# A change to a kernel

A Trainium2 kernel in raw Bass. Each change is traced through the code before it is run; then its result is given, and at the end why.

## The inputs

The reference program's inputs, by name, type and shape:

~~~text
x: float32 [64, 64, 256]
ctx_1024: float32 [64, 256, 256]
mask_BxS2_bf0: bool [64, 256]
L0_xattn_Wq: float32 [256, 256]
L0_xattn_bq: float32 [256]
L0_xattn_Wk: float32 [256, 256]
L0_xattn_bk: float32 [256]
L0_xattn_Wv: float32 [256, 256]
L0_xattn_bv: float32 [256]
L0_xattn_Wo: float32 [256, 256]
L0_xattn_bo: float32 [256]
L0_attn_Wq: float32 [256, 128]
L0_attn_Wk: float32 [256, 128]
L0_attn_Wg1: float32 [256, 16]
L0_attn_Wg2: float32 [16, 128]
L0_attn_Wv: float32 [256, 256]
L0_attn_Wg: float32 [256, 256]
L0_attn_bg: float32 [256]
L0_attn_Wo: float32 [256, 256]
L0_ffn_shared_gate: float32 [256, 704]
L0_ffn_shared_up: float32 [256, 704]
L0_ffn_shared_down: float32 [704, 256]
L0_ffn_routed_gate: float32 [7, 256, 704]
L0_ffn_routed_up: float32 [7, 256, 704]
L0_ffn_routed_down: float32 [7, 704, 256]
L0_ffn_Wr: float32 [256, 7]
L0_ffn_routing_bias: float32 [7]
~~~

## The kernel

This version passes the check below. Parts that the changes do not touch are left out, as marked.

~~~python
from contextlib import ExitStack
import numpy as np
import concourse.bass as bass
from concourse import mybir
ALU = mybir.AluOpType
ACT = mybir.ActivationFunctionType
AX = mybir.AxisListType
F32 = mybir.dt.float32
BF16 = mybir.dt.bfloat16
F16 = mybir.dt.float16
I32 = mybir.dt.int32
U32 = mybir.dt.uint32
U8 = mybir.dt.uint8
P = 128
D = 256
DK = D // P
NB, SQ, SK = 64, 64, 256
# ... lines 18 to 24 left out
HID = 704
HT = (HID + P - 1) // P
HR = HID - (HT - 1) * P
HH = HID // 2
NE, TOPK = 7, 2
NTILE = NB * SQ // P
R = 2 * P
NHALF = (NB * SQ * TOPK + NE * (P - 1)) // P
NMIX = (NE + 1) // 2
NFULL = NHALF // 2 - NMIX
NSLOT = NFULL + NMIX
NEXP = NFULL + 2 * NMIX
NT = NTILE * P // R + NSLOT
EW_UP, EW_DOWN = DK * 2 * HID, HT * D
EW = EW_UP + EW_DOWN
EARLY = 1
LAST = 6
NROWS = 3
WORK = 9140
FIRST = NTILE * P // R - LAST
MID = FIRST + NSLOT
CHUNKS = [(0, 2 * HID), (2 * HID, 4 * HID), (EW_UP, EW_UP + HT * D // 2), (EW_UP + HT * D // 2, EW)]
NCHUNK = len(CHUNKS)
HALF = HT * R // 2
GROUP = 4
W_SCALE = 2.0 ** 6
NEG = -(2.0 ** 127)
CONST = {}
_at = 0
for _name, _n in (("ident", P), ("hidden", SK), ("cosq", HC), ("sinq", HC),
                  ("par", 2), ("head4", 4), ("gla", NCH * CH), ("upper", P), ("eps", 1), ("lnscale", 1),
                  ("one", 1), ("tile", NEXP), ("desc", NE), ("iota", P), ("rowid", TOPK), ("spare", 2),
                  ("tnum", NTILE)):
# ... lines 58 to 61 left out
def constants():
    c = np.zeros((P, NCONST + TABLE_WORDS), np.float32)
    p = np.arange(P)
    def put(name, a):
        lo, hi = CONST[name]
        c[:, lo:hi] = np.broadcast_to(np.asarray(a, np.float32).reshape(-1, hi - lo), (P, hi - lo))
# ... lines 68 to 81 left out
    put("gla", (np.arange(SQ)[None, :] >= (p % SQ)[:, None]) * (1.0 / W_SCALE ** 2))
# ... lines 83 to 89 left out
    put("rowid", p[:, None] * NTILE + NB * SQ * np.arange(TOPK)[None, :])
    put("spare", TOPK * NB * SQ + 1 + p[:, None] + P * np.arange(2)[None, :])
    put("tnum", 1 + np.arange(NTILE)[None, :])
    ck, sk = rope(np.arange(SK), 1.0 / W_SCALE)
# ... lines 94 to 98 left out
    before = (t[:, None] < CH * np.arange(NCH)[None, :])[:, :, None] * 1.0 - (t[:, None] <= t[None, :])[:, None, :]
    to_key = np.einsum("bd,sci->bscdi", np.eye(2), before).reshape(P, NCH * P)
    sums = np.concatenate([to_query, to_key], 1).astype(np.float16)
    c[:, NCONST + 2 * SK:] = sums.view(np.float32)
# ... lines 103 to 113 left out
def wait(eng, sem, value):
    if isinstance(value, int) and value <= 0:
        return
    eng.wait_ge(sem, value)
# ... lines 118 to 122 left out
def program(nc, stack, x, ctx_in, pad, xWq, xbq, xWk, xWv, xWo, xbo, gWq, gWk, gWg1, gWg2, gWv,
# ... lines 124 to 128 left out
    token_in = nc.dram_tensor("token_in", [NTILE * P, D], F32, kind="Internal").ap()
    choice_out = nc.dram_tensor("choice_out", [TOPK * NTILE * P + 2 * P, D], F32, kind="Internal").ap()
    experts = sb("experts", [P, 1 + NE, EW])
    x2_all = sb("x2_all", [P, NTILE, D])
    cst = sb("cst", [P, NCONST])
    logits = sb("logits", [P, NTILE, NE])
    work = sb("work", [P, WORK])
    arenas = [[experts[:, EARLY:, :].rearrange("p e n -> p (e n)"), 0, (1 + NE - EARLY) * EW],
              [work[:, :], 0, WORK]]
    def place(n, which=None):
# ... lines 139 to 143 left out
    def const(name):
        lo, hi = CONST[name]
        return cst[:, lo:hi]
# ... lines 147 to 149 left out
    probs_t = [[place(8 * P).bitcast(F16).rearrange("p (m n) -> p m n", n=P) for _ in range(2)] for _ in range(2)]
# ... lines 151 to 153 left out
    def halves(k, n):
        return [place(k * n // 2).bitcast(F16).rearrange("p (k n) -> p k n", k=k) for _ in range(2)]
# ... lines 156 to 171 left out
    x_in = [place(D) for _ in range(3)]
    x_res = place(D)
    pad_in = [place(2 * SK // 4).bitcast(U8).rearrange("p (b j) -> p b j", b=2) for _ in range(2)]
    masks = [place(2 * SK // 2).bitcast(BF16).rearrange("p (b j) -> p b j", b=2) for _ in range(2)]
    ctx_rows = place(4 * D).rearrange("p (t n) -> p t n", t=4)
    ctx_s = place(4 * D).bitcast(F16).rearrange("p (a t n) -> p a t n", a=2, t=4)
    k_cos_t = [place(2 * SK) for _ in range(2)]
    k_sin_t = [place(2 * SK) for _ in range(2)]
    k_t = [place(2 * SK).rearrange("p (b j) -> p b j", b=2) for _ in range(2)]
# ... lines 181 to 186 left out
    probs = [place(8 * SK).rearrange("p (s j) -> p s j", s=8) for _ in range(2)]
    probs_s = [[place(4 * SK).bitcast(F16).rearrange("p (a n) -> p a n", a=2) for _ in range(2)] for _ in range(2)]
    v_s = [[h.rearrange("p t (h c) -> p t h c", h=8) for h in halves(4, 8 * VC)] for _ in range(2)]
    heads_out = [place(8 * HC).rearrange("p (h c) -> p h c", h=8) for _ in range(2)]
    heads_t = place(2 * 2 * SQ).rearrange("p (a b i) -> p a b i", a=2, b=2)
    neg_max = [place(8) for _ in range(2)]
    row_inv = [place(8) for _ in range(2)]
    x1 = [place(D) for _ in range(2)]
    x1n = place(D)
    x1n_s = place(D).bitcast(F16).rearrange("p (a n) -> p a n", a=2)
    g_v = [place(D) for _ in range(2)]
# ... lines 198 to 203 left out
    log_gate_s = [place(P // 2).bitcast(F16) for _ in range(2)]
# ... lines 205 to 215 left out
    x2n = [place(D) for _ in range(2)]
# ... lines 217 to 222 left out
    shared_raw = x2_all[:, NTILE - EW // D:, :].rearrange("p t d -> p (t d)")
# ... lines 224 to 226 left out
    stats = [place(10) for _ in range(3)]
    warena = [0]
    def place2(n):
        warena[0] += n
        assert warena[0] <= WORK
        return work[:, warena[0] - n:warena[0]]
    e_rows = place2(2 * D).rearrange("p (a d) -> p a d", a=2)
    e_rows_t = [place2(2 * DK * R // 2).bitcast(F16).rearrange("p (m n) -> p m n", n=R) for _ in range(NROWS)]
    e_silu = place2(HALF)
    e_hid = place2(HALF)
    e_hid_s = [place2(HT * R // 2).bitcast(F16).rearrange("p (c n) -> p c n", c=HT) for _ in range(2)]
    e_y = place2(2 * D).rearrange("p (a d) -> p a d", a=2)
    w_raw = [place2(2 * HID) for _ in range(2)] + \
        [experts[:, NE - 1, k * 2 * HID:(k + 1) * 2 * HID] for k in range(3)] + \
        [experts[:, NE, k * 2 * HID:(k + 1) * 2 * HID] for k in range(2)]
    w_tok = place2(TOPK * NTILE).rearrange("p (c t) -> p c t", c=TOPK)
    row_out, row_in = (place2(2 * NSLOT) for _ in range(2))
    tile_e = place2(FIRST + NEXP).bitcast(I32)
    experts_h = experts[:, :, :].bitcast(F16)
    results = experts[:, 1:, :].rearrange("p e n -> p (e n)")[:, 0:TOPK * NTILE * D]\
        .rearrange("p (c t d) -> p c t d", c=TOPK, t=NTILE)
    spread = experts[:, 3:6, :].rearrange("p e n -> p (e n)")
    n_lane, n_tile = TOPK * NTILE * P // 2, TOPK * NTILE * 2 * NSLOT
    lane_hot = spread[:, 0:n_lane].bitcast(F16).rearrange("p (c t l) -> p c t l", c=TOPK, t=NTILE)
    half_hot = spread[:, n_lane:n_lane + n_tile].bitcast(F16)\
        .rearrange("p (c t v j) -> p c t v j", c=TOPK, t=NTILE, v=2)
    rt = [0]
    def place3(n):
        rt[0] += n
        assert rt[0] <= EW
        return experts[:, NE, rt[0] - n:rt[0]]
    L = NTILE * NE
    te = lambda a: a.rearrange("p (t e) -> p t e", e=NE)
    et = lambda a: a.rearrange("p (e t) -> p e t", e=NE)
    r_z, r_e, r_p, r_c, r_eq = (te(place3(L)) for _ in range(5))
    r_oh = [te(place3(L)) for _ in range(TOPK)]
# ... lines 263 to 265 left out
    r_m = place3(6 * NTILE).rearrange("p (k t) -> p k t", k=6)
# ... lines 267 to 269 left out
    r_ni, r_oi = (place3(NE).bitcast(I32) for _ in range(2))
    r_t = place3(NEXP * NE).rearrange("p (j e) -> p j e", e=NE)
    r_tf = place3(NEXP)
    r_to, r_tm = (place3(2 * NMIX) for _ in range(2))
    r_bias = place3(NE)
    r_ones = place3(P)
    ct = lambda a: a.rearrange("p (c t) -> p c t", c=TOPK)
    r_slot, r_lane, r_half = (ct(place3(TOPK * NTILE)) for _ in range(3))
    r_lane_i, r_half_i = (ct(place3(TOPK * NTILE).bitcast(I32)) for _ in range(2))
    r_found = place3(2 * 2 * NSLOT).rearrange("p (v j) -> p v j", v=2)
    r_none, r_row = (place3(2 * NSLOT) for _ in range(2))
    ps = stack.enter_context(nc.psum_tensor("ps", [P, 8, 512], F32))
    ps_flat = ps[:, :, :].rearrange("p b n -> p (b n)")
    bank_ta, bank_tb, bank_ma, bank_mb = (ps[:, k, :] for k in range(4, 8))
    S = {}
    for name in """
        add_x1_done add_x2_done chunk_hi_ready chunk_lo_ready cleared consts_loaded ctx_high_done ctx_low_done
        decay_abs_done decay_log_done decay_low_done down_done exps0_0_done exps0_2_done exps1_done fill_ready
# ... lines 288 to 290 left out
        hid_lo_ready hid_ready k_add_done k_cos_done k_sin_done key_exp_done kv_high kv_loaded kv_split
        lane_hot_ready last_store load_ctx_done log_decay_done logits_copy_done logits_done max0_done max1_done
# ... lines 293 to 296 left out
        slots_read split_x2n_done start_loaded start_mm start_ready sum_decay_done sum_step table_ready
# ... lines 298 to 301 left out
        x2n_copy_done x_norm_done x_rstd_done x_stats_done xn_copy_done y_ready y_stored
    """.split():
        S[name] = sem(name)
# ... lines 305 to 309 left out
    group_loaded = [sem(f"group_loaded{k}") for k in range(NTILE // GROUP)]
# ... lines 311 to 313 left out
    out_tiles = out.rearrange("(q b) s d -> q (b s) d", b=2)
    token_in_t = token_in.rearrange("(p t) d -> t p d", p=P)
    tokens = token_in.bitcast(F16).rearrange("(p t a) d -> t a p d", a=2, p=P)
    choices = choice_out[0:TOPK * NTILE * P, :].rearrange("(c p t) d -> p c t d", c=TOPK, p=P)
# ... lines 318 to 324 left out
    def _(sp):
        sp.dma_start(cst[:, :], consts_in[:, 0:NCONST]).then_inc(S["consts_loaded"], 16)
        def load_x(p):
            wait(sp, S["residual_done"], p - 2)
# ... lines 329 to 335 left out
        def turn_ctx(p):
            sp.wait_ge(S["ctx_low_done"], p + 1)
            wait(sp, S["proj_v1_done"], p)
# ... lines 339 to 390 left out
        def load_chunk(n):
            wait(sp, S["chunk_lo_ready"], CHUNK_AFTER[n] + 1)
            if CHUNK_PLACE[n] >= 5:
                sp.wait_ge(S["table_ready"], 1)
            e, c = n // NCHUNK, n % NCHUNK
            raw, done = w_raw[CHUNK_PLACE[n]], chunk_loaded[CHUNK_SEM[n]]
            if c < DK:
                sp.dma_start(raw[:, 0:HID], rgate[e, c * P:(c + 1) * P, :]).then_inc(done, 16)
                sp.dma_start(raw[:, HID:HID + HR], rup[e, c * P:(c + 1) * P, HID - HR:]).then_inc(done, 16)
                sp.dma_start(raw[:, HID + HR:2 * HID], rup[e, c * P:(c + 1) * P, 0:HID - HR]).then_inc(done, 16)
            else:
                k = HT // 2
                lo, hi = (c - DK) * k * P, min((c - DK + 1) * k * P, HID)
                full = (hi - lo) // P
                sp.dma_start(raw[:, 0:full * D].rearrange("p (c n) -> p c n", n=D),
                              rdown[e, lo:lo + full * P, :].rearrange("(c p) n -> p c n", p=P)).then_inc(done, 16)
                if full < k:
                    for at in (0, HR):
                        sp.dma_start(raw[at:at + HR, full * D:k * D], rdown[e, lo + full * P:hi, :])\
                            .then_inc(done, 16)
        def turn_rows(t, rows):
            wait(sp, S["up_done"], 2 * (t - NROWS) + 2)
            apart(sp)
            for a in range(2):
                sp.dma_start_transpose(e_rows_t[t % NROWS][:, :, a * P:(a + 1) * P], rows[a]).then_inc(rows_turned[t % NROWS], 16)
        def turn_tokens(t, pair):
            turn_rows(t, [tokens[pair, a] for a in range(2)])
        def turn_gathered(t):
            sp.wait_ge(S["slots_loaded"], (t - FIRST + 1) * 32)
            turn_rows(t, [e_rows[:, a, :].bitcast(F16) for a in range(2)])
        sp.dma_start(r_bias, rbias.partition_broadcast(P)).then_inc(S["consts_loaded"], 16)
        turn_tokens(0, 0)
        sp.wait_ge(S["cleared"], 1)
        for n in range(5):
            load_chunk(n)
        for t in range(1, NROWS):
            turn_tokens(t, t)
        for t in range(FIRST):
            for n in chunks_of(t):
                for m in range(5, NCHUNK * NE):
                    if max(m - 4, CHUNK_AFTER[m] + 1) == n:
                        load_chunk(m)
            if t + NROWS < FIRST:
                turn_tokens(t + NROWS, t + NROWS)
        for t in range(FIRST, MID):
            turn_gathered(t)
        for t in range(MID, NT):
# ... lines 438 to 449 stand in the diff
        pool.wait_ge(S["consts_loaded"], 16)
        for k in range(2):
            ins = nc.gpsimd.tensor_tensor(ident_2[:, k * SQ:(k + 1) * SQ], ident[:, 0:SQ], ident[:, SQ:P], ALU.add)
        ins.then_inc(S["fill_ready"], 1)
        def load_shared():
            w, s = shared_raw, S["shared_loaded"]
            up = w[:, 0:EW_UP].rearrange("p (k c n) -> p k c n", k=DK, c=2)
            down = w[:, EW_UP:].rearrange("p (c n) -> p c n", c=HT)
            main = (HT - 1) * P
            pool.dma_start(up[:, :, 0, :], sgate.rearrange("(k p) n -> p k n", p=P)).then_inc(s, 16)
            pool.dma_start(up[:, :, 1, 0:HR], sup.rearrange("(k p) n -> p k n", p=P)[:, :, main:]).then_inc(s, 16)
            pool.dma_start(up[:, :, 1, HR:], sup.rearrange("(k p) n -> p k n", p=P)[:, :, 0:main]).then_inc(s, 16)
            pool.dma_start(down[:, 0:HT - 1, :], sdown[0:main, :].rearrange("(c p) n -> p c n", p=P)).then_inc(s, 16)
            for at in (0, HR):
                pool.dma_start(down[at:at + HR, HT - 1, :], sdown[main:, :]).then_inc(s, 16)
        def g_qheads(p):
            pool.wait_ge(S["g_queries_done"], p + 1)
            nc.gpsimd.tensor_tensor(q_heads.rearrange("p b c h t -> p (b c) h t"), bc(qs_t.rearrange("p (m t) -> p m t", t=CH), 2, 4),
                                    bc(bc(const("head4"), 1, 2 * NCH), 3, CH), ALU.mult).then_inc(S["g_qheads_done"], 1)
        def k_add0(p):
            pool.wait_ge(S["k_cos_done"], 2 * p + 2)
            nc.gpsimd.tensor_tensor(k_t[0].rearrange("p b j -> p (b j)"), k_cos_t[0], k_sin_t[0], ALU.add)\
                .then_inc(S["k_add_done"], 1)
        def k_add1(p):
            pool.wait_ge(S["k_sin_done"], 2 * p + 1)
            nc.gpsimd.tensor_tensor(k_t[1].rearrange("p b j -> p (b j)"), k_cos_t[1], k_sin_t[1], ALU.add)\
                .then_inc(S["k_add_done"], 1)
        def x1n_low(p):
            pool.wait_ge(S["x1n_high_done"], p + 1)
            nc.gpsimd.tensor_tensor(x1n_s[:, 1, :], x1n, x1n_s[:, 0, :], ALU.subtract).then_inc(S["x1n_low_done"], 1)
        def residual(p):
            nc.gpsimd.tensor_tensor(x_res, x_in[p % 3], b_o, ALU.add).then_inc(S["residual_done"], 1)
        def rope_q(p):
            pool.wait_ge(S["q_bias_done"], p + 1)
            sin = const("sinq").rearrange("p (i e) -> p i e", e=2)
            src = q_nat.rearrange("p (h i e) -> p h i e", h=H, e=2)
            dst = q_swap.rearrange("p (h i e) -> p h i e", h=H, e=2)
            for e in range(2):
                ins = nc.gpsimd.tensor_tensor(dst[:, :, :, e], src[:, :, :, 1 - e], bc(sin[:, :, e], 1, H), ALU.mult)
            ins.then_inc(S["rope_q_done"], 1)
        def ctx_low(p):
            pool.wait_ge(S["ctx_high_done"], p + 1)
            nc.gpsimd.tensor_tensor(ctx_s[:, 1], ctx_rows, ctx_s[:, 0], ALU.subtract).then_inc(S["ctx_low_done"], 1)
# ... lines 493 to 516 left out
        def x2_norm(p):
            pool.wait_ge(S["x2_rstd_done"], 2 * p + 2)
            apart(pool)
            nc.gpsimd.tensor_scalar(x2n[p % 2], x2_all[:, p, :], stats[2][:, 6:7], stats[2][:, 9:10], ALU.subtract, ALU.mult)\
# ... lines 521 to 554 left out
        def scatter(t):
            pool.wait_ge(S["y_ready"], t + 1)
# ... lines 557 to 563 left out
        for t in range(FIRST, MID):
# ... lines 565 to 567 left out
        for t in range(MID - 3, MID):
            scatter(t)
        pool.wait_ge(S["y_stored"], 32 * NSLOT)
        pool.wait_ge(S["down_done"], MID)
        for m in range(NTILE // GROUP):
            tiles = slice(m * GROUP, (m + 1) * GROUP)
            pool.dma_start(results[:, :, tiles, :], choices[:, :, tiles, :]).then_inc(group_loaded[m], 16)
        for m in range(2 * FIRST // GROUP):
            tiles = slice(m * GROUP, (m + 1) * GROUP)
            pool.wait_ge(S["sum_step"], TOPK * (m + 1))
            pool.dma_start(out_tiles[tiles].rearrange("t p d -> p t d"), x2_all[:, tiles, :])\
                .then_inc(S["first_stored"], 16)
    @block.tensor
    def _(pe):
# ... lines 582 to 586 left out
        def product(bank, lhs, rhs, done, last=True):
# ... lines 588 to 591 left out
        def split_product(bank, lhs, rhs, done, last=True):
# ... lines 593 to 598 left out
        def blocks(halves, lo=None, hi=None):
            return [[h[:, k, lo:hi] for k in range(h.shape[1])] for h in halves]
        def scores(p, b, done):
            for r in range(4):
                half = slice(SQ * (r % 2), SQ * (r % 2) + SQ)
                pe.matmul(ps[:, r, :].rearrange("p (g j) -> p g j", g=2), ident_2[half, :],
                          bc(masks[p % 2][half, b, :], 1, 2), start=True, stop=False)
            for g in range(2):
                for r in range(4):
                    rows = slice(32 * r, 32 * r + 32)
                    ins = pe.matmul(ps[:, r, g * SK:(g + 1) * SK], q_t[rows, g, b, :, :].rearrange("p a i -> p (a i)"),
                                    k_t[g][rows, b, :], start=False, stop=(g == 1))
# ... lines 611 to 626 left out
        def g_products(done):
            for c in range(NCH):
                for b in range(2):
                    for r in range(4):
                        q = slice(32 * r, 32 * r + 32)
# ... lines 632 to 634 left out
        def g_weigh(values, bank, done):
            for h in range(H):
                for b in range(2):
                    rows = slice(SQ * b, SQ * b + SQ)
                    ins = pe.matmul(bank[rows, h * GV:(h + 1) * GV],
                                    a_t[rows, h // 4, h % 4, :, :].rearrange("p c t -> p (c t)"),
                                    values[rows, h * GV:(h + 1) * GV], start=True, stop=True)
            ins.then_inc(done, 1)
        def proj_k00(p):
            wait(pe, S["decay_abs_done"], 2 * p - 2)
            if p == 1:
                wait(pe, S["v_lo1_done"], p)
# ... lines 647 to 649 left out
        def proj_k01(p):
            pe.wait_ge(S["turn_ctx_done"], 16 * (p + 1))
            wait(pe, S["add_x1_done"], p - 1)
# ... lines 653 to 659 left out
        def proj_k11(p):
            wait(pe, S["exps1_done"], 4 * p - 2)
# ... lines 662 to 664 left out
        def proj_v0(p):
            wait(pe, S["g_copy_done"], p - 2)
# ... lines 667 to 671 left out
        def proj_v1(p):
            wait(pe, S["normalise0_done"], 2 * p)
# ... lines 674 to 676 left out
        def turn_xn(p):
            pe.wait_ge(S["x_norm_done"], p + 1)
            if 1 <= p <= 2:
                wait(pe, S["v_lo0_done"], p)
# ... lines 681 to 689 left out
        def scores0(p):
            pe.wait_ge(S["k_add_done"], 2 * p + 2)
            pe.wait_ge(S["q_heads_done"], p + 1)
            wait(pe, S["g_mask_done"], 4 * p - 4)
# ... lines 694 to 703 left out
        def weigh1(p):
            pe.wait_ge(S["turn_p10_done"], 16 * (p + 1))
            pe.wait_ge(S["turn_p11_done"], 16 * (p + 1))
            wait(pe, S["gate_silu_done"], p)
# ... lines 708 to 727 left out
        def sum_decay(p):
            pe.wait_ge(S["decay_low_done"], p + 1)
            wait(pe, S["gn_copy_done"], p)
# ... lines 731 to 750 left out
        def g_scores(p):
            pe.wait_ge(S["g_keys_done"], p + 1)
            pe.wait_ge(S["g_qheads_done"], p + 1)
            wait(pe, S["x2n_copy_done"], p - 1)
# ... lines 755 to 826 left out
        def columns(out, t, k, es, at):
            n = R // len(es)
            for r, e in enumerate(es):
                for kk in range(DK):
                    for a, b in ((0, 0), (0, 1), (1, 0)):
                        lo = a * EW + 2 * kk * HID + at
                        ins = pe.matmul(out[:, r * n:(r + 1) * n], experts_h[:, e, lo:lo + P],
# ... lines 834 to 836 left out
        def up(t, k, es, half):
            wait(pe, rows_turned[t % NROWS], (t // NROWS + 1) * 32)
            blocks_of = range(half * HT // 2, (half + 1) * HT // 2)
            wait(pe, S["silu_ready"], t * 2 + half)
# ... lines 841 to 843 left out
            wait(pe, S["hid_ready"], t * 2 + half)
            for c in blocks_of:
                if c < HT - 1:
                    ins = columns(ps[:, 4 + c // 2, (c % 2) * R:(c % 2 + 1) * R], t, k, es, HID + HR + c * P)
            ins.then_inc(S["up_done"], 1)
        def down(t, es):
            wait(pe, S["hid_lo_ready"], t * 2 + 2)
            wait(pe, S["y_ready"], t)
            for r in range(2):
                out, rows, e = ps[:, 7, r * D:(r + 1) * D], slice(r * P, (r + 1) * P), es[r % len(es)]
                for c in range(HT - 1):
                    for a, b in ((0, 0), (0, 1), (1, 0)):
                        at = b * EW + EW_UP + c * D
                        pe.matmul(out, e_hid_s[a][:, c, rows], experts_h[:, e, at:at + D],
                                  start=(c == 0 and a + b == 0), stop=False)
                at = EW_UP + (HT - 1) * D
                pe.matmul(out, e_hid_s[0][:, HT - 1, rows], experts_h[:, e, at:at + D], start=False, stop=False)
                ins = pe.matmul(out, e_hid_s[0][0:HR, HT - 1, rows], experts_h[0:HR, e, EW + at:EW + at + D],
                                start=False, stop=True)
            ins.then_inc(S["down_done"], 1)
        pe.wait_ge(S["kv_split"], 8)
        pe.wait_ge(S["cleared"], 1)
        pe.wait_ge(S["logits_copy_done"], 1 * NPAIR)
        up(0, 0, SHARED, 0)
        pe.wait_ge(S["route_step"], ROUTE_SELECTED)
        sel = r_sel.rearrange("p t e -> p (t e)")
        pe.matmul(bank_mb[:, L:2 * L], const("upper"), sel, start=True, stop=True).then_inc(S["route_mm"], 1)
        pe.matmul(bank_mb[:, 0:L], r_ones, sel, start=True, stop=True).then_inc(S["route_mm"], 1)
        up(0, 0, SHARED, 1)
        pe.wait_ge(S["route_step"], ROUTE_SELECTED + 6)
        def tile(t, k, e, e_before):
            up(t, k, e, 0)
            down(t - 1, e_before)
            up(t, k, e, 1)
        for t in range(1, TABLE):
            tile(t, t % NROWS, SHARED, SHARED)
        pe.wait_ge(S["lane_hot_ready"], TOPK)
        pe.wait_ge(S["route_step"], ROUTE_HOT)
        pe.wait_ge(S["y_ready"], TABLE - 1)
        for c in range(TOPK):
            for t in range(NTILE):
                ins = pe.matmul(ps[:, 7, 0:4 * NSLOT], lane_hot[:, c, t, :],
                                half_hot[:, c, t, :, :].rearrange("p v j -> p (v j)"),
                                start=(c == 0 and t == 0), stop=(c == TOPK - 1 and t == NTILE - 1))
        ins.then_inc(S["slot_mm"], 1)
        pe.wait_ge(S["slots_read"], 1)
        for t in range(TABLE, FIRST):
            tile(t, t % NROWS, SHARED, SHARED)
        pe.wait_ge(S["chunk_lo_ready"], NCHUNK * NE)
        def experts_of(t):
            j = t - FIRST
            at = [FIRST + j] if j < NFULL else [FIRST + NFULL + 2 * (j - NFULL) + r for r in range(2)]
            return [pe.value_load(tile_e[0:1, k:k + 1], min_val=0, max_val=NE) for k in at]
        e_before = SHARED
        for t in range(FIRST, MID):
            es = experts_of(t)
            tile(t, t % NROWS, es, e_before)
            e_before = es
# ... lines 902 to 908 stand in the diff
            nc.scalar.activation(dst, src, ACT.Copy).then_inc(done, 1)
        def two_blocks(dst, bank, done):
            copy(dst, bank[:, 0:D].rearrange("p (k n) -> p k n", k=DK), done)
        def ln_exp(st, done, p):
            nc.scalar.activation(st[:, 8:9], st[:, 7:8], ACT.Ln, bias=const("eps")).then_inc(done, 1)
            act.wait_ge(done, 2 * p + 1)
            nc.scalar.activation(st[:, 9:10], st[:, 8:9], ACT.Exp, scale=-0.5).then_inc(done, 1)
        def exps(b, r, done):
            for g in range(2):
                s = 2 * r + g
                ins = nc.scalar.activation(probs[b][:, s, :], ps[:, r, g * SK:(g + 1) * SK], ACT.Exp,
                                           bias=neg_max[b][:, s:s + 1])
            ins.then_inc(done, 1)
        def exps00(p):
            act.wait_ge(S["max0_done"], 2 * p + 1)
            exps(0, 0, S["exps0_0_done"])
        def exps01(p):
            exps(0, 1, S["exps0_0_done"])
        def exps02(p):
            act.wait_ge(S["max0_done"], 2 * p + 2)
            exps(0, 2, S["exps0_2_done"])
        def exps03(p):
            exps(0, 3, S["exps0_2_done"])
        def exps10(p):
            exps(1, 0, S["exps1_done"])
        def exps11(p):
            act.wait_ge(S["max1_done"], 2 * p + 1)
            exps(1, 1, S["exps1_done"])
        def exps12(p):
            act.wait_ge(S["max1_done"], 2 * p + 2)
            exps(1, 2, S["exps1_done"])
        def exps13(p):
            exps(1, 3, S["exps1_done"])
        def probs_high(b, m, done):
            copy(probs_s[b][m][:, 0, :], probs[b][:, 4 * m:4 * m + 4, :].rearrange("p s j -> p (s j)"), done)
        def p_hi00(p):
            act.wait_ge(S["exps0_0_done"], 2 * p + 2)
            probs_high(0, 0, S["p_hi0_done"])
        def p_hi01(p):
            act.wait_ge(S["exps0_2_done"], 2 * p + 2)
            probs_high(0, 1, S["p_hi0_done"])
        def p_hi10(p):
            act.wait_ge(S["exps1_done"], 4 * p + 2)
# ... lines 952 to 977 left out
        def decay_log(p):
            act.wait_ge(S["decay_abs_done"], 2 * p + 2)
            nc.scalar.activation(kg_abs, kg_abs, ACT.Exp, scale=-1.0 / W_SCALE).then_inc(S["decay_log_done"], 1)
# ... lines 981 to 991 left out
        def v_hi0(p):
            act.wait_ge(S["proj_v0_done"], p + 1)
            nc.scalar.activation(v_s[p % 2][0][:, 2 * 0:2 * 0 + 2, :, 0:2 * HC],
                                 ps[:, 6, :].rearrange("p (t h c) -> p t h c", t=2, h=8), ACT.Copy,
                                 scale=1 / W_SCALE).then_inc(S["v_hi0_done"], 1)
        def v_hi1(p):
            act.wait_ge(S["proj_v1_done"], p + 1)
            nc.scalar.activation(v_s[p % 2][0][:, 2 * 1:2 * 1 + 2, :, 0:2 * HC],
                                 ps[:, 7, :].rearrange("p (t h c) -> p t h c", t=2, h=8), ACT.Copy,
                                 scale=1 / W_SCALE).then_inc(S["v_hi1_done"], 1)
# ... lines 1002 to 1019 left out
        def gate_exp(p):
            act.wait_ge(S["proj_vg_done"], p + 1)
            nc.scalar.activation(gate_e, ps[:, 5, D:2 * D], ACT.Exp, scale=-1 / W_SCALE).then_inc(S["gate_exp_done"], 1)
# ... lines 1023 to 1026 left out
        def g_values(p):
            nc.scalar.activation(g_v[p % 2], ps[:, 5, 0:D], ACT.Copy, scale=1 / W_SCALE).then_inc(S["g_values_done"], 1)
# ... lines 1029 to 1077 left out
        assert len(first) == START_DMAS
# ... lines 1079 to 1092 left out
        assert count[0] == WEIGHT_DMAS
        act.wait_ge(S["consts_loaded"], 16)
        act.wait_ge(S["kv_loaded"], 64)
        nc.scalar.activation(w_k_s[0][:, :, 0, :], w_kv[:, 0], ACT.Copy, scale=W_SCALE).then_inc(S["kv_high"], 1)
        nc.scalar.activation(w_v_s[0], w_kv[:, 1], ACT.Copy, scale=W_SCALE).then_inc(S["kv_high"], 1)
        for s in range(STEPS):
            step(s)
            if s == SHARED_HIGH:
                act.wait_ge(S["shared_loaded"], 96)
                nc.scalar.activation(experts_h[:, 0, 0:EW], shared_raw, ACT.Copy, scale=W_SCALE)\
# ... lines 1103 to 1105 left out
        def silu(t, half):
            wait(act, S["gate_done"], t * 2 + half + 1)
            wait(act, S["hid_ready"], t * 2 + half)
            nc.scalar.activation(e_silu, ps_flat[:, 512 + half * HALF:512 + (half + 1) * HALF], ACT.Silu,
                                 scale=1 / W_SCALE).then_inc(S["silu_ready"], 1)
        def hidden_high(t, half):
            wait(act, S["hid_ready"], t * 2 + half + 1)
            wait(act, S["down_done"], t)
            c = slice(half * HT // 2, (half + 1) * HT // 2)
            copy(e_hid_s[0][:, c, :].rearrange("p c n -> p (c n)"), e_hid, S["hid_hi_ready"])
        def chunk_high(n):
# ... lines 1117 to 1123 left out
            lo, hi = CHUNKS[c]
            nc.scalar.activation(experts_h[:, 1 + e, lo:hi], w_raw[CHUNK_PLACE[n]][:, 0:hi - lo], ACT.Copy,
                                 scale=W_SCALE).then_inc(S["chunk_hi_ready"], 1)
        def chunks(t, part):
            for n in part_of(chunks_of(t), part):
# ... lines 1129 to 1141 left out
        for t in range(FIRST, NT - 1):
            tile(t, t % 2)
        for half in range(2):
            silu(NT - 1, half)
            hidden_high(NT - 1, half)
    @block.vector
    def _(dve):
# ... lines 1149 to 1154 left out
        def normalise(b, bank, done, p):
# ... lines 1156 to 1158 left out
            for a in range(2):
                rows = slice(SQ * a, SQ * a + SQ)
                ins = v.tensor_tensor(heads_out[b][rows], av[rows, :, a * HC:(a + 1) * HC], bc(row_inv[b][rows, :], 2, HC), ALU.mult)
# ... lines 1162 to 1166 left out
        def split_weights():
            dve.wait_ge(S["weights_loaded"], 16 * WEIGHT_DMAS)
            v.tensor_scalar(bias_s[0:SQ, :], b_g[0:SQ, :], W_SCALE, None, ALU.mult).then_inc(S["gla_split"], 1)
            dve.wait_ge(S["gla_split"], 1)
            v.scalar_tensor_tensor(out=bias_s[32:SQ, :], in0=b_g[32:SQ, :], scalar=W_SCALE,
# ... lines 1172 to 1175 left out
            v.tensor_reduce(head_mean, w_v, AX.X, ALU.add).then_inc(S["gla_split"], 1)
# ... lines 1177 to 1181 left out
            for k, (w, (high, low)) in enumerate(((w_gqk, w_gqk_s), (w_gvg, w_gvg_s))):
                v.tensor_scalar(high, w, W_SCALE, None, ALU.mult).then_inc(S["gla_split"], 1)
                dve.wait_ge(S["gla_split"], 6 + 2 * k)
                v.scalar_tensor_tensor(out=low, in0=w, scalar=W_SCALE, in1=high, op0=ALU.mult, op1=ALU.subtract)\
                    .then_inc(S["gla_split"], 1)
        def rotate(dst, bank, e, g, table, done):
            v.scalar_tensor_tensor(out=dst.rearrange("p (b j) -> p b j", b=2), in0=bank.rearrange("p (b j) -> p b j", b=2),
                                   scalar=b_cols[:, 2 * e + g:2 * e + g + 1], in1=bc(table, 1, 2), op0=ALU.add, op1=ALU.mult)\
# ... lines 1190 to 1201 left out
        def v_lo0(p):
            dve.wait_ge(S["v_hi0_done"], p + 1)
            v.scalar_tensor_tensor(out=v_s[p % 2][1][:, 2 * 0:2 * 0 + 2, :, 0:2 * HC],
                                   in0=ps[:, 6, :].rearrange("p (t h c) -> p t h c", t=2, h=8), scalar=1 / W_SCALE,
                                   in1=v_s[p % 2][0][:, 2 * 0:2 * 0 + 2, :, 0:2 * HC],
                                   op0=ALU.mult, op1=ALU.subtract).then_inc(S["v_lo0_done"], 1)
        def v_lo1(p):
            dve.wait_ge(S["v_hi1_done"], p + 1)
            v.scalar_tensor_tensor(out=v_s[p % 2][1][:, 2 * 1:2 * 1 + 2, :, 0:2 * HC],
                                   in0=ps[:, 7, :].rearrange("p (t h c) -> p t h c", t=2, h=8), scalar=1 / W_SCALE,
# ... lines 1212 to 1232 left out
        def q_bias(p):
            dve.wait_ge(S["proj_q_done"], p + 1)
            v.tensor_tensor(q_nat, ps[:, 6, 0:D], b_q, ALU.add).then_inc(S["q_bias_done"], 1)
# ... lines 1236 to 1239 left out
        def q_add(p):
            dve.wait_ge(S["q_cos_done"], p + 1)
            dve.wait_ge(S["rope_q_done"], p + 1)
            v.tensor_tensor(q_rot, q_rot, q_swap, ALU.add).then_inc(S["q_add_done"], 1)
        def gate_silu(p):
            dve.wait_ge(S["g_values_done"], p + 1)
            v.scalar_tensor_tensor(out=gate_i, in0=ps[:, 5, D:2 * D], scalar=1 / W_SCALE, in1=gate_i, op0=ALU.mult, op1=ALU.mult)\
# ... lines 1247 to 1253 left out
        def g_variance(p):
            dve.wait_ge(S["g_square_done"], p + 1)
            v.tensor_reduce(g_stat[:, 1, :], g_sq.rearrange("p (h c) -> p h c", h=H), AX.X, ALU.add).then_inc(S["g_variance_done"], 1)
# ... lines 1257 to 1265 left out
        def decay_abs(p):
            dve.wait_ge(S["proj_kg_done"], p + 1)
            bank = ps[:, 7, 0:P]
            v.tensor_scalar(kg_min, bank, 1 / W_SCALE, 0.0, ALU.mult, ALU.min).then_inc(S["decay_abs_done"], 1)
            dve.wait_ge(S["decay_abs_done"], 2 * p + 1)
            v.scalar_tensor_tensor(out=kg_abs, in0=kg_min, scalar=-2.0 * W_SCALE, in1=bank, op0=ALU.mult, op1=ALU.add)\
# ... lines 1272 to 1289 left out
        def x2_stats(p):
            dve.wait_ge(S["add_x2_done"], p + 1)
            stats_of(stats[2], x2_all[:, p, :], S["x2_stats_done"], p)
# ... lines 1293 to 1300 left out
        def add_x1(p):
            dve.wait_ge(S["proj_out_done"], p + 1)
            v.tensor_tensor(x1[p % 2], ps[:, 5, 0:D], x_res, ALU.add).then_inc(S["add_x1_done"], 1)
        def add_x2(p):
            dve.wait_ge(S["g_proj_done"], p + 1)
            v.tensor_tensor(x2_all[:, p, :], ps[:, 0, 0:D], x1[p % 2], ALU.add).then_inc(S["add_x2_done"], 1)
# ... lines 1307 to 1318 left out
        def start_bias(p):
# ... lines 1320 to 1322 left out
            v.tensor_tensor(b_o, ps[:, 0, D:2 * D], b_o, ALU.add).then_inc(S["start_ready"], 1)
        def start_split(p):
            dve.wait_ge(S["start_mm"], 2)
            w_kg = ps[:, 2, 0:DK * P].rearrange("p (k n) -> p k n", k=DK)
            v.tensor_scalar(w_kg_s[0], w_kg, W_SCALE, None, ALU.mult).then_inc(S["start_ready"], 1)
            dve.wait_ge(S["start_ready"], 9)
            v.scalar_tensor_tensor(out=w_kg_s[1], in0=w_kg, scalar=W_SCALE, in1=w_kg_s[0], op0=ALU.mult, op1=ALU.subtract)\
# ... lines 1330 to 1374 left out
        v.scalar_tensor_tensor(out=w_k_s[1][:, :, 0, :], in0=w_kv[:, 0], scalar=W_SCALE, in1=w_k_s[0][:, :, 0, :],
# ... lines 1376 to 1382 left out
        v.scalar_tensor_tensor(out=w_v_s[1], in0=w_kv[:, 1], scalar=W_SCALE, in1=w_v_s[0], op0=ALU.mult, op1=ALU.subtract)\
            .then_inc(S["kv_split"], 1)
        v.tensor_scalar(b_cols[:, 0:4], b_cols[:, 0:4], W_SCALE, None, ALU.mult).then_inc(S["kv_split"], 1)
        for a in range(2):
            v.tensor_copy(bv_rows[:, a, :], b_cols[:, 4 + a:5 + a].to_broadcast([P, P])).then_inc(S["start_ready"], 1)
        for s in range(STEPS):
# ... lines 1389 to 1391 left out
            if s == SHARED_LOW:
                dve.wait_ge(S["kv_high"], 3)
                v.scalar_tensor_tensor(out=experts_h[:, 0, EW:], in0=shared_raw, scalar=W_SCALE,
                                       in1=experts_h[:, 0, 0:EW], op0=ALU.mult, op1=ALU.subtract)\
                    .then_inc(S["kv_split"], 1)
        def hidden(t, half):
            wait(dve, S["up_done"], t * 2 + half + 1)
            wait(dve, S["silu_ready"], t * 2 + half + 1)
            wait(dve, S["hid_lo_ready"], t * 2 + half)
            n = HALF - half * R
            ins = v.scalar_tensor_tensor(out=e_hid[:, 0:n], in0=ps_flat[:, 2048 + half * HALF:2048 + half * HALF + n],
                                         scalar=1 / W_SCALE, in1=e_silu[:, 0:n], op0=ALU.mult, op1=ALU.mult)
            if half:
                ins = v.scalar_tensor_tensor(out=e_hid[0:HR, n:], in0=ps[HR:P, 3, R:2 * R], scalar=1 / W_SCALE,
                                             in1=e_silu[0:HR, n:], op0=ALU.mult, op1=ALU.mult)
            ins.then_inc(S["hid_ready"], 1)
        def hidden_low(t, half):
            wait(dve, S["hid_hi_ready"], t * 2 + half + 1)
            n = HALF - half * R
            c = slice(half * HT // 2, (half + 1) * HT // 2 - half)
            high, low = (h[:, c, :].rearrange("p c n -> p (c n)") for h in e_hid_s)
            ins = v.tensor_tensor(low, e_hid[:, 0:n], high, ALU.subtract)
            if half:
                tail = e_hid_s[0][:, HT - 1, :]
                ins = v.tensor_tensor(tail[HR:P], e_hid[0:HR, n:], tail[0:HR], ALU.subtract)
            ins.then_inc(S["hid_lo_ready"], 1)
# ... lines 1418 to 1427 left out
        link(v.tensor_tensor(r_z, logits[:, :, :], bc(r_bias, 1, NTILE), ALU.mult))
        dve.wait_ge(S["route_exp"], 1)
        link(v.tensor_scalar(r_c, r_e, 1.0, None, ALU.add))
        link(v.reciprocal(r_p, r_c))
        desc = bc(const("desc"), 1, NTILE)
        for c in range(TOPK):
# ... lines 1434 to 1438 left out
            if c == 0:
                link(v.scalar_tensor_tensor(out=r_p, in0=r_oh[0], scalar=-4.0, in1=r_p, op0=ALU.mult, op1=ALU.add))
        link(v.memset(r_ones, 1.0))
        link(v.tensor_tensor(r_sel, r_oh[0], r_oh[1], ALU.add))
        assert count[0] == ROUTE_SELECTED
        hidden(0, 0)
        hidden_low(0, 0)
        link(v.tensor_tensor(r_m[:, 3, :], r_m[:, 0, :], r_m[:, 1, :], ALU.add))
        link(v.reciprocal(r_m[:, 4, :], r_m[:, 3, :]))
        for c in range(TOPK):
            link(v.tensor_tensor(w_tok[:, c, :], r_m[:, c, :], r_m[:, 4, :], ALU.mult))
# ... lines 1450 to 1452 left out
        for e in range(NE):
            link(v.tensor_tensor_scan(r_cum[:, :, e], r_tot[:, :, e], r_tot[:, :, e], 0.0, ALU.add, ALU.bypass))
        hidden(0, 1)
        hidden_low(0, 1)
        link(v.tensor_scalar(r_ni, r_cum[:, NTILE - 1, :], float(P - 1), None, ALU.add))
# ... lines 1458 to 1463 left out
        v.tensor_tensor_scan(r_even_to, r_even, r_even, 0.0, ALU.add, ALU.bypass)
        link(v.tensor_tensor_scan(r_odd_to, r_odd, r_odd, 0.0, ALU.add, ALU.bypass))
# ... lines 1466 to 1468 left out
        v.tensor_scalar(r_odd_end, r_odd_to, r_base, None, ALU.add)
        v.tensor_scalar(r_start, r_start, float(P), None, ALU.mult)
        link(v.tensor_scalar(r_jump, r_jump, r_base, float(P), ALU.add, ALU.mult))
        link(v.scalar_tensor_tensor(out=r_jump, in0=r_even_to, scalar=-float(P), in1=r_jump, op0=ALU.mult, op1=ALU.add))
        link(v.tensor_tensor(r_pos, r_cum, r_tot, ALU.subtract))
        link(v.tensor_tensor(r_pos, r_pos, r_in, ALU.add))
        link(v.tensor_tensor(r_eq, r_pos, bc(r_limit, 1, NTILE), ALU.is_ge))
        v.tensor_tensor(r_pos, r_pos, bc(r_start, 1, NTILE), ALU.add)
        link(v.tensor_tensor(r_eq, r_eq, bc(r_jump, 1, NTILE), ALU.mult))
        link(v.tensor_tensor(r_pos, r_pos, r_eq, ALU.add))
        for c in range(TOPK):
            link(v.tensor_tensor(r_c, r_oh[c], r_pos, ALU.mult))
            link(v.tensor_reduce(r_slot[:, c, :], r_c, AX.X, ALU.add))
# ... lines 1482 to 1486 left out
        assert count[0] == ROUTE_PARTS
        odd_halves = slice(NFULL, NEXP)
        link(v.tensor_tensor(r_t, bc(const("tile"), 2, NE), bc(r_even_to, 1, NEXP), ALU.is_ge))
        link(v.tensor_reduce(r_tf, r_t, AX.X, ALU.add))
        link(v.tensor_tensor(r_t[:, 0:2 * NMIX, :], bc(const("tile")[:, odd_halves], 2, NE), bc(r_odd_end, 1, 2 * NMIX), ALU.is_ge))
        v.tensor_scalar(r_tm, r_tf[:, odd_halves], float(NE), None, ALU.is_ge)
        link(v.tensor_reduce(r_to, r_t[:, 0:2 * NMIX, :], AX.X, ALU.add))
        link(v.scalar_tensor_tensor(out=r_to, in0=r_to, scalar=-float(NE), in1=r_tm, op0=ALU.add, op1=ALU.mult))
        link(v.tensor_tensor(r_tf[:, odd_halves], r_tf[:, odd_halves], r_to, ALU.add))
        link(v.tensor_scalar(r_tf, r_tf, 1.0, float(NE), ALU.add, ALU.min))
        link(v.memset(tile_e, 0))
        link(v.tensor_copy(tile_e[:, FIRST:FIRST + NEXP], r_tf))
        def half_of(c):
            link(v.tensor_tensor(half_hot[:, c, :, 1, :], bc(r_half[:, c, :], 2, 2 * NSLOT),
                                 bc(const("iota")[:, 0:2 * NSLOT], 1, NTILE), ALU.is_equal))
        def lanes_of(c):
            v.tensor_tensor(lane_hot[:, c, :, :], bc(r_lane[:, c, :], 2, P), bc(const("iota"), 1, NTILE), ALU.is_equal)\
# ... lines 1504 to 1507 left out
        def half_tiles(c):
            link(v.tensor_tensor(half_hot[:, c, :, 1, :], half_hot[:, c, :, 1, :], bc(const("tnum"), 2, 2 * NSLOT),
                                 ALU.mult))
        def read_slots():
            dve.wait_ge(S["slot_mm"], 1)
            v.tensor_copy(r_found.rearrange("p v j -> p (v j)"), ps[:, 7, 0:4 * NSLOT]).then_inc(S["slots_read"], 1)
# ... lines 1514 to 1516 left out
            link(v.tensor_tensor(none, none, bc(const("spare"), 1, NSLOT), ALU.mult))
            link(v.tensor_tensor(r_row, r_found[:, 0, :], r_found[:, 1, :], ALU.add))
            link(v.scalar_tensor_tensor(out=r_row, in0=r_row, scalar=-1.0, in1=r_none, op0=ALU.add, op1=ALU.add))
# ... lines 1520 to 1522 left out
        def shared_result(t, pair):
            wait(dve, S["down_done"], t + 1)
            x2 = x2_all[:, 2 * pair:2 * pair + 2, :].rearrange("p t d -> p (t d)")
            v.scalar_tensor_tensor(out=x2, in0=ps[:, 7, :], scalar=1 / W_SCALE, in1=x2, op0=ALU.mult, op1=ALU.add)\
                .then_inc(S["y_ready"], 1)
        def result(t):
            wait(dve, S["down_done"], t + 1)
            wait(dve, S["y_stored"], t * 32 - 32 * FIRST)
            v.tensor_scalar(e_y.rearrange("p a d -> p (a d)"), ps[:, 7, :], 1 / W_SCALE, None, ALU.mult)\
                .then_inc(S["y_ready"], 1)
        def chunk_low(n):
            dve.wait_ge(S["chunk_hi_ready"], n + 1)
            e, c = n // NCHUNK, n % NCHUNK
            lo, hi = CHUNKS[c]
            w = experts_h[:, 1 + e, :]
            v.scalar_tensor_tensor(out=w[:, EW + lo:EW + hi], in0=w_raw[CHUNK_PLACE[n]][:, 0:hi - lo], scalar=W_SCALE,
                                   in1=w[:, lo:hi], op0=ALU.mult, op1=ALU.subtract)\
                .then_inc(S["chunk_lo_ready"], 1)
        def chunks(t, part):
            for n in part_of(chunks_of(t), part):
                chunk_low(n)
        def shared_tile(t):
            hidden(t, 0)
            chunks(t, 0)
            shared_result(t - 1, t - 1)
            hidden_low(t, 0)
            chunks(t, 1)
            hidden(t, 1)
            hidden_low(t, 1)
        def slot_tile(t):
            hidden(t, 0)
            result(t - 1)
            hidden_low(t, 0)
            hidden(t, 1)
            hidden_low(t, 1)
        for t in range(1, TABLE):
            hidden(t, 0)
            chunks(t, 0)
            shared_result(t - 1, t - 1)
            hidden_low(t, 0)
            if t <= TOPK:
                lanes_of(t - 1)
                half_of(t - 1)
            chunks(t, 1)
            hidden(t, 1)
            hidden_low(t, 1)
            if t <= TOPK:
                half_rows(t - 1)
                half_tiles(t - 1)
        assert count[0] == ROUTE_HOT
        read_slots()
        for t in range(TABLE, FIRST):
            shared_tile(t)
        hidden(FIRST, 0)
        shared_result(FIRST - 1, FIRST - 1)
        hidden_low(FIRST, 0)
        hidden(FIRST, 1)
# ... lines 1580 to 1610 stand in the diff
SHARED_LOW = 9
# ... lines 1612 to 1618 stand in the diff
    return range(sum(CHUNKS_AT[:t]), sum(CHUNKS_AT[:t + 1]))
SHARED = [0]
BOUND = float(np.exp(60.0) * GK ** -0.5)
LOWEST = -30000.0
START_DMAS = 3 + 16
ROUTE_SELECTED = 3 + 5 * TOPK + 1 + 2
ROUTE_PARTS = ROUTE_SELECTED + 4 + 2 + NE + 9 + 5 + 2 * TOPK + 5
ROUTE_HOT = ROUTE_PARTS + 9 + 3 * TOPK
_SPARE = NCHUNK * (NE - 2)
CHUNK_PLACE = [n % 5 if n < _SPARE else (0, 1, 5, 6, 0, 1, 0, 1)[n - _SPARE] for n in range(NCHUNK * NE)]
CHUNK_SEM = [k if k < 5 else k - 3 for k in CHUNK_PLACE]
CHUNK_AFTER = [max([m for m in range(n) if CHUNK_SEM[m] == CHUNK_SEM[n]], default=-1) for n in range(NCHUNK * NE)]
_INS = ["x", "ctx_1024", "mask_BxS2_bf0", "L0_xattn_Wq", "L0_xattn_bq", "L0_xattn_Wk", "L0_xattn_Wv", "L0_xattn_Wo", "L0_xattn_bo", "L0_attn_Wq", "L0_attn_Wk", "L0_attn_Wg1", "L0_attn_Wg2",
        "L0_attn_Wv", "L0_attn_Wg", "L0_attn_bg", "L0_attn_Wo", "L0_ffn_shared_gate", "L0_ffn_shared_up",
        "L0_ffn_shared_down", "L0_ffn_routed_gate", "L0_ffn_routed_up", "L0_ffn_routed_down", "L0_ffn_Wr",
        "L0_ffn_routing_bias"]
def kernel(**inputs):
    import concourse.bacc as bacc
    from concourse.bass_utils import run_bass_kernel_spmd
    nc = bacc.Bacc("TRN2", target_bir_lowering=False, num_devices=1)
    arrays, args = {}, []
    for name in _INS:
        a = np.ascontiguousarray(inputs[name])
        arrays["in_" + name] = a
        args.append(nc.dram_tensor("in_" + name, a.shape, mybir.dt.from_np(a.dtype), kind="ExternalInput").ap())
    arrays["bias_cols"] = bias_columns(np.asarray(inputs["L0_xattn_bk"]), np.asarray(inputs["L0_xattn_bv"]))
    args.append(nc.dram_tensor("bias_cols", [P, 6], F32, kind="ExternalInput").ap())
    arrays["constants"] = constants()
    args.append(nc.dram_tensor("constants", [P, NCONST + TABLE_WORDS], F32, kind="ExternalInput").ap())
    args.append(nc.dram_tensor("out", [NB, SQ, D], F32, kind="ExternalOutput").ap())
    build(nc, *args)
    result = run_bass_kernel_spmd(nc, [arrays], core_ids=[0])
    return result.results[0]["out"]
~~~

## The check

Each version is built for the chip and then run in the instruction-level simulator with its race detector on. The run must end, and the outputs must be finite and agree with the reference within bounds. A version can fail by a data race, a semaphore race, a deadlock, NaN or inf, wrong values, a read of memory that it has not written, or a refusal by the build. The simulator fills memory that was never written with NaN and refuses most reads of bytes that still belong to an earlier tile. The race detector takes semaphore waits and drains, with what follows from them, as order. Queue order serves between TensorE's matmuls and transposes, except in the row-tile case below; on another engine it does not order a compute instruction's write after an earlier compute instruction's read, whatever the distance. It also counts as data races, when nothing orders them, two engines on one PSUM bank and 32-partition quadrant, reads included; two matmuls from different row tiles of one tiling mode into one bank and quadrant; and two Pool instructions in which different Q7 cores both read or both write the same 16 partitions, the cores being counted from each operand's start partition. A wait on an engine's compute instruction covers its earlier compute instructions. Most reads of SBUF or PSUM bytes last written under another tensor's name are refused, padding included.

## Change 1, to the kernel above

~~~diff
--- before.py
+++ after.py
@@ -438,12 +438,11 @@
             turn_tokens(t, t - NSLOT)
         for t in range(MID, NT):
             pair = t - NSLOT
-            tiles = slice(2 * pair, 2 * pair + 2)
             sp.wait_ge(S["sum_step"], TOPK * (2 * pair // GROUP + 1))
-            sp.wait_ge(S["y_ready"], t + 1)
-            sp.dma_start(out_tiles[tiles].rearrange("t p d -> p t d"), x2_all[:, tiles, :])\
-                .then_inc(S["last_store"], 16)
-        sp.wait_ge(S["last_store"], 16 * LAST)
+            for r in range(2):
+                sp.wait_ge(S["y_ready"], t + 1 + r * (t == NT - 1))
+                sp.dma_start(out_tiles[2 * pair + r], x2_all[:, 2 * pair + r, :]).then_inc(S["last_store"], 16)
+        sp.wait_ge(S["last_store"], 2 * 16 * LAST)
         sp.wait_ge(S["first_stored"], 16 * (2 * FIRST // GROUP))
     @block.gpsimd
     def _(pool):
@@ -902,7 +901,21 @@
         tile(MID, MID % NROWS, SHARED, e_before)
         for t in range(MID + 1, NT):
             tile(t, t % NROWS, SHARED, SHARED)
-        down(NT - 1, SHARED)
+        wait(pe, S["y_ready"], NT - 1)
+        for part in range(2):
+            wait(pe, S["hid_lo_ready"], 2 * NT - 1 + part)
+            for r in range(2):
+                out, rows = ps[:, 7 - 7 * r, 0:D], slice(r * P, (r + 1) * P)
+                for c in range(part * HT // 2, (part + 1) * HT // 2 - part):
+                    for a, b in ((0, 0), (0, 1), (1, 0)):
+                        lo = b * EW + EW_UP + c * D
+                        pe.matmul(out, e_hid_s[a][:, c, rows], experts_h[:, 0, lo:lo + D],
+                                  start=(c == 0 and a + b == 0), stop=False)
+                if part:
+                    lo = EW_UP + (HT - 1) * D
+                    pe.matmul(out, e_hid_s[0][:, HT - 1, rows], experts_h[:, 0, lo:lo + D], start=False, stop=False)
+                    pe.matmul(out, e_hid_s[0][0:HR, HT - 1, rows], experts_h[0:HR, 0, EW + lo:EW + lo + D],
+                              start=False, stop=True).then_inc(S["down_done"], 1)
     @block.scalar
     def _(act):
         def copy(dst, src, done):
@@ -1580,31 +1593,38 @@
         hidden_low(FIRST, 1)
         for t in range(FIRST + 1, MID):
             slot_tile(t)
-        def combine(m):
+        def combine(m, c):
             dve.wait_ge(group_loaded[m], 16)
-            for c in range(TOPK):
-                wait(dve, S["sum_step"], TOPK * m + c)
-                for t in range(m * GROUP, (m + 1) * GROUP):
-                    x2 = x2_all[:, t, :]
-                    ins = v.scalar_tensor_tensor(out=x2, in0=results[:, c, t, :], scalar=w_tok[:, c, t:t + 1], in1=x2,
-                                                 op0=ALU.mult, op1=ALU.add)
-                ins.then_inc(S["sum_step"], 1)
+            wait(dve, S["sum_step"], TOPK * m + c)
+            for t in range(m * GROUP, (m + 1) * GROUP):
+                x2 = x2_all[:, t, :]
+                ins = v.scalar_tensor_tensor(out=x2, in0=results[:, c, t, :], scalar=w_tok[:, c, t:t + 1], in1=x2,
+                                             op0=ALU.mult, op1=ALU.add)
+            ins.then_inc(S["sum_step"], 1)
         slot_tile(MID)
         done = 0
+        def sums(n):
+            nonlocal done
+            for k in range(done, done + n):
+                combine(k // TOPK, k % TOPK)
+            done += n
         for t in range(MID + 1, NT):
             hidden(t, 0)
-            wait(dve, S["sum_step"], TOPK * done)
+            wait(dve, S["sum_step"], done)
             shared_result(t - 1, t - 1 - NSLOT)
             hidden_low(t, 0)
+            dve.wait_ge(S["y_ready"], t)
+            sums(SUMS_AT[t - MID - 1][0])
             hidden(t, 1)
             hidden_low(t, 1)
-            dve.wait_ge(S["y_ready"], t)
-            for _ in range(GROUPS_AT[t - MID - 1]):
-                combine(done)
-                done += 1
-        assert done == NTILE // GROUP
-        dve.wait_ge(S["sum_step"], TOPK * done)
-        shared_result(NT - 1, NT - 1 - NSLOT)
+            sums(SUMS_AT[t - MID - 1][1])
+        assert done == TOPK * NTILE // GROUP
+        dve.wait_ge(S["sum_step"], done)
+        for r in range(2):
+            wait(dve, S["down_done"], NT + r)
+            x2 = x2_all[:, 2 * (NT - 1 - NSLOT) + r, :]
+            v.scalar_tensor_tensor(out=x2, in0=ps[:, 7 - 7 * r, 0:D], scalar=1 / W_SCALE, in1=x2, op0=ALU.mult, op1=ALU.add)\
+                .then_inc(S["y_ready"], 1)
 STEPS = NPAIR + 9
 SPLIT_STEP = 3
 SHARED_HIGH = 4
@@ -1612,7 +1632,7 @@
 WEIGHT_DMAS = 4 + 3
 TABLE = 4
 CHUNKS_AT = (0, 2, 2, 3, 3, 3, 3, 4, 4, 4)
-GROUPS_AT = (1, 2, 2, 2, 1)
+SUMS_AT = ((0, 3), (1, 3), (1, 3), (1, 3), (1, 0))
 def part_of(chunks, part):
     return chunks[2:] if part else chunks[:2]
 def chunks_of(t):
~~~

### Trace

1. The diff, hunk by hunk.
- SP: each pair MID..NT-1 is stored by two DMAs, one per 128-row tile. Semaphores `sum_step`, `y_ready`, `last_store`; buffer `x2_all`; target `out_tiles`.
- PE: `down(NT - 1, SHARED)` becomes an inline loop over `part` and `r`, using banks 7 and 0, with `hid_lo_ready` and two increments of `down_done`.
- DVE `combine`: takes one choice `c` per call.
- DVE tail: `sums(n)` runs at two places per tile, the `y_ready` wait moves ahead of `hidden(t, 1)`, and the last result splits into two ops.
- `GROUPS_AT` becomes `SUMS_AT`.

2. Constants. NTILE = 32, R = 256, HT = 6, HR = 64, HALF = 768. NHALF = 9081 // 128 = 70, NMIX = 4, NFULL = 31, NSLOT = 35, NT = 16 + 35 = 51, FIRST = 10, MID = 45. The tail runs t = 46..50, five trips, and `SUMS_AT` has five entries. Its sum is 3 + 4 + 4 + 4 + 1 = 16 = TOPK * 8, so `assert done == TOPK * NTILE // GROUP` holds.

3. SP stores. For t = 45, pair = 10: `sum_step` >= 2 * (20 // 4 + 1) = 12, `y_ready` >= 46, tiles 20 and 21. For t = 47, pair = 12: 14 and 48. For t = 50, pair = 15: 16, then `y_ready` 51 for r = 0 and 52 for r = 1. Is 52 ever reached? Tiles 0..49 give one increment each, 50 in all, and the final DVE loop gives 51 and 52. Shapes: `out_tiles[i]` is [128, 256] and `x2_all[:, i, :]` is [128, 256]. `last_store` gets 12 DMAs of 16 = 192, and `2 * 16 * LAST` = 192. The Trainium skill's DMA page warns that an intermediate count of a semaphore shared by DMAs in flight proves nothing; this wait asks for the whole total, so no partial value can meet it.

4. Are the stored bytes final? Tile 20 is written by `shared_result(45, 10)`, which gives `y_ready` 46, and by combines k = 10 and 11, which give `sum_step` 12. Both are waited for, and no later DVE op names tile 20. Tile 31 takes k = 14 and 15 and the last op with r = 1, behind 16 and 52. For t = 50, r = 0, tile 30 is final at 51 while DVE may still write tile 31; those are different bytes.

5. PE semaphore values. `wait(pe, S["y_ready"], NT - 1)` is 50, given by `shared_result(49, 14)`, the last reader of bank 7, so the new start in bank 7 follows that read. `hid_lo_ready` counts two per tile: after (50, 0) it is 101, after (50, 1) it is 102. The loop waits 2 * 51 - 1 + part = 101, then 102. `down_done` stands at 50 from tiles 0..49; r = 0 makes 51 and r = 1 makes 52, and DVE waits `NT + r` = 51, 52. The `hidden_high(50, .)` wait is 50, so the first new increment is not needed there.

6. PE coverage. Part 0 takes c in range(0, 3), three products each; part 1 takes range(3, 5), then block 5 by the 128-row product and the HR-row product. Removed `down` took c = 0..4 plus the same two products: same set. Addresses `b * EW + EW_UP + c * D` in expert 0 match. `start` is true once per bank, at c = 0, a = b = 0 in part 0; part 1 has c >= 3, so it never restarts. Do the two open groups spoil each other's `has_written` bits? By the Trainium skill's PSUM page a first matmul clears only its own 2 KiB bank, and the groups lie in banks 7 and 0.

7. Does part 0 read hidden blocks that are still being written? It reads `e_hid_s[0]` and `e_hid_s[1]` blocks 0..2. `hidden_low(50, 0)` writes low 0..2 after waiting `hid_hi_ready` 101, so 101 on `hid_lo_ready` covers both halves. Meanwhile ACT `hidden_high(50, 1)` writes high blocks 3..5, and DVE `hidden_low(50, 1)` writes low 3 and 4 and the rows HR:P of high block 5. None is in 0..2. Part 1's blocks are covered by 102.

8. Bank 0: who else touches it? In the expert phase silu reads flat columns 512..2047 (banks 1 to 3), `hidden` reads 2048..3583 (banks 4 to 6) and bank 3, and `down` uses bank 7. The printed up products go to banks `4 + c // 2`. The gate products (lines 841 to 843) are left out, but silu's read range places their results in banks 1 to 3. In the printed lines, the earlier users of bank 0 on ACT and DVE are `exps` on ACT and `add_x2`, `start_bias` on DVE, all in the attention phase. PE's `y_ready` 50 covers every earlier DVE instruction, and `hid_lo_ready` 101 came after DVE waited on ACT's `hid_hi_ready` 101, covering ACT's earlier reads. The stale contents are overwritten by `start`. No unordered access appears.

9. PSUM collisions at the end. On r = 0 of part 1 PE finishes bank 7 and increments; DVE reads `ps[:, 7, 0:D]` while PE writes bank 0 for r = 1. Different banks. DVE reads bank 0 only after 52. During part 0, `hidden(50, 1)` reads banks 4 to 6 and 3, and silu banks 1 to 3; neither is 7 or 0. The 64-row matmul sits after a 128-row one in the same bank, a different tiling mode, in PE queue order.

10. Final DVE op: `in0` [128, 256] from one PSUM bank, `in1` in SBUF, fp32: one PSUM tensor input, legal. Row half r of the 256-row tile is `rows = r * P`, matching tile 30 + r, as the old `r * D` columns did.

11. DVE combine order. t = 46: sums 0 then 3, k = 0, 1, 2, i.e. (0,0), (0,1), (1,0). t = 47: first `wait(dve, S["sum_step"], 3)`, then `shared_result(46, 11)`, `y_ready` >= 47, then k = 3, later k = 4, 5, 6. t = 50: wait 15, k = 15. Could two DVE updates of a tile run unordered? `combine` waits `sum_step` >= 2m + c = k, so each follows the one before, whose last instruction covers its four. `shared_result` at t waits for all prior sums, and sums after it wait `y_ready` >= t, which it supplies. The last two ops wait `sum_step` 16. Closed at every crossing, including k = 13 and 14 in one trip at t = 49.

12. Early loads. Does k = 3 at t = 47, before `hidden(47, 1)`, need something that waits on it? `group_loaded` needs `y_stored` 1120 and `down_done` 45, which PE reaches inside tile 45. Pool issues all eight loads before its first `sum_step` wait. No cycle. At the end, part 1 needs 102, which needs `up_done` 102; `up(50, 1)` is issued before the inline loop. No cycle there either.

13. Pool stores groups 0..4 at `sum_step` 2(m + 1); both choices are then done, as before, since the count still grows one per (m, c). `nonlocal done` binds the `done = 0` of the vector function. `GROUPS_AT` has no other printed use.

14. Weighing. Every counter matches and every moved access has its wait. The riskiest new access is the r = 1 accumulation into bank 0, closed by `wait(pe, S["y_ready"], NT - 1)` with the `hid_lo_ready` wait, and read back only after `wait(dve, S["down_done"], NT + r)`. The forecast is a pass, with a small reserve for the unprinted gate lines.

Verdict before the run: it passes the check (chance of passing: 92 in 100).

### Result

The version passed the check.

## Why change 1 passed

A near version failed with a data race:

~~~text
RaceCondition: Single-core race (core 0)
READ(x2_all) without proper synchronization with prior op WRITE(x2_all) which is DVE instruction #1958, but this READ is only synchronized with DVE instructions through #1957.
Prior Instruction I-39877 : DVE TensorScalarPtr wait:S[down_done]>=50 out=[dt.float32@x2_all_set+7168:[[8192, 128], [1, 512]]] in=[dt.float32@ps_set+3584:[[4096, 128], [1, 512]], 0.015625, dt.float32@x2_all_set+7168:[[8192, 128], [1, 512]]] op0=AluOpType.mult reverse0=False op1=AluOpType.add reverse1=False apply_transpose=False is_tensor_scalar_addr=False is_scalar_tensor_tensor=True is_tensor_tensor_scan=False negate_second_output=False  update:S[y_ready]++1
[cut]
~~~

From that version to this one:

~~~diff
--- before.py
+++ after.py
@@ -1614,8 +1614,8 @@
             shared_result(t - 1, t - 1 - NSLOT)
             hidden_low(t, 0)
+            dve.wait_ge(S["y_ready"], t)
             sums(SUMS_AT[t - MID - 1][0])
             hidden(t, 1)
             hidden_low(t, 1)
-            dve.wait_ge(S["y_ready"], t)
             sums(SUMS_AT[t - MID - 1][1])
         assert done == TOPK * NTILE // GROUP
@@ -1633,5 +1633,5 @@
 TABLE = 4
 CHUNKS_AT = (0, 2, 2, 3, 3, 3, 3, 4, 4, 4)
-SUMS_AT = ((0, 2), (2, 2), (2, 2), (2, 2), (2, 0))
+SUMS_AT = ((0, 3), (1, 3), (1, 3), (1, 3), (1, 0))
 def part_of(chunks, part):
     return chunks[2:] if part else chunks[:2]
~~~

The easiest place to break is trip t = 50. `shared_result(49, 14)` writes tiles 28 and 29 of `x2_all`. Then `sums(1)` runs k = 15, which reads tiles 28 to 31 on the same engine. The line between them, `dve.wait_ge(S["y_ready"], t)` with t = 50, waits for that write's own increment.

The near version shows what the line prevents. Its writer is `x2_all_set+7168`, 512 columns, tiles 28 and 29, waiting `S[down_done]>=50`: `shared_result(49, 14)`. With `SUMS_AT` of (0, 2) and then (2, 2), fourteen calls are done before t = 50, so the reader is likely k = 14 in that trip's first `sums`, ahead of the old `y_ready` wait. The `hidden_low` between waits on `hid_hi_ready`, which leads back only to `hidden(50, 0)`, issued before the writer.

The new counts alone would leave k = 15 in the same place (not run). The kernel before the change was protected because its wait stood directly before the combines.

The deciding rule, from the check's statement and the message: a DVE read of bytes that an earlier DVE instruction wrote needs a wait or an explicit drain that covers the write. The Trainium skill's VectorE page agrees for back-to-back ops, whose reads came out stale without a semaphore. It also measured that one intervening DVE op removes this, and `hidden_low` intervenes here, so the detector is the stricter of the two.

On a chip. No chip run of this version is shown, and a pass in the simulator leaves that open.

The trace in hindsight. The forecast was right. Step 11 decided it: "sums after it wait `y_ready` >= t, which it supplies". Step 14 ranked bank 0 as riskiest, but the near version broke where step 11 looked.

Step 8 is false in "2048..3583": half 1 has n = 512 and starts at 2816, so the flat range ends at 3327, still banks 4 to 6. Step 9 is false in "`hidden(50, 1)` reads banks 4 to 6 and 3": columns 2816 to 3327 are banks 5 and 6, plus bank 3. Its "silu banks 1 to 3" is too wide as well: only `silu(50, 1)` can still run then, and its columns 1280 to 2047 are banks 2 and 3. None of these slips reaches bank 0 or 7.

Step 8 inferred the banks of the gate products, whose lines are left out, from silu's read range; the clean run settles that doubt for the simulator.

To carry over. When work is moved earlier in a VectorE stream, check that the wait on the preceding write to the same tiles moves ahead of it, and run the last trip, where the read tiles meet those just written.
